# A change to a kernel

A Trainium2 kernel in Tile for eight cores. Each change is traced through the code before it is run; then its result is given, and at the end why.

## The inputs

From the reference program:

~~~python
kernel_name = 'mk_sandwich_d1_jaxref_r4_64e541'
~~~

The reference program's inputs, by name, type and shape, before any split over the cores:

~~~text
L0_attn_x: bfloat16 [2, 2048, 256]
L0_attn_Wq: bfloat16 [256, 256]
L0_attn_Wk: bfloat16 [256, 256]
L0_attn_Wv: bfloat16 [256, 256]
L0_attn_Wo: bfloat16 [256, 256]
L0_attn_q_norm_w: bfloat16 [16]
L0_attn_k_norm_w: bfloat16 [16]
L0_ffn_w1_w: bfloat16 [1024, 256]
L0_ffn_w1_s: bfloat16 [1024]
L0_ffn_w2_w: bfloat16 [1024, 256]
L0_ffn_w2_s: bfloat16 [1024]
L0_ffn_h1_w: bfloat16 [1024, 1024]
L0_ffn_h1_s: bfloat16 [1024]
L0_ffn_h2_w: bfloat16 [1024, 1024]
L0_ffn_h2_s: bfloat16 [1024]
L0_ffn_w3_w: bfloat16 [256, 1024]
L0_ffn_w3_s: bfloat16 [256]
~~~

## The kernel

This version passes the check below.

~~~python
import functools
import numpy as np
import ml_dtypes
import concourse.bass as bass
import concourse.tile as tile
from concourse import mybir
from concourse.libnrt import (
    TRN2_NUM_CORES_PER_NODE,
    PhysicalAddress,
    get_dma_mask_from_physical,
    logical_to_physical_core_id,
)
from concourse.kernels.custom_comms.subchip_allgather import CoreProgram, Write, plan as quad_plan
ACT = mybir.ActivationFunctionType
ALU = mybir.AluOpType
F32 = mybir.dt.float32
BF16 = mybir.dt.bfloat16
T, D, H, HD = 2048, 256, 16, 16
NCH = 4
HID = 1024
ALL8 = ("core_a", "core_b", "hbm")
GROUPS = [list(range(8))]
def input_shard_spec():
    return {
        "L0_attn_x": ("core_a", None, None),
        "L0_ffn_w1_w": (ALL8, None),
        "L0_ffn_w1_s": (ALL8,),
        "L0_ffn_w2_w": (ALL8, None),
        "L0_ffn_w2_s": (ALL8,),
        "L0_ffn_h1_w": (ALL8, None),
        "L0_ffn_h1_s": (ALL8,),
        "L0_ffn_h2_w": (ALL8, None),
        "L0_ffn_h2_s": (ALL8,),
        "L0_ffn_w3_w": (None, ALL8),
    }
@functools.cache
def chip_plan():
    node = TRN2_NUM_CORES_PER_NODE
    phys = [logical_to_physical_core_id(lg, 0, trn_type="TRN2") for lg in range(node)]
    progs = {}
    for lg, ps in enumerate(phys):
        first = lg - lg % 8
        masks = [(pd, get_dma_mask_from_physical(ps, pd)) for pd in phys[first : first + 8]]
        taken, writes = 0, {}
        for pd, mask in sorted(masks, key=lambda m: bin(m[1]).count("1")):
            mine = [e for e in range(16) if (mask & ~taken) >> e & 1][:2]
            assert len(mine) == 2
            engines = sum(1 << e for e in mine)
            taken |= engines
            writes[pd] = Write(pd, engines)
        progs[ps] = CoreProgram(ps, lg % 8, tuple(writes[pd] for pd, _ in masks))
    return tuple(progs[ph] for ph in range(node))
def _tables():
    inv = 1.0 / 10000.0 ** (np.arange(0, HD, 2, dtype=np.float32) / HD)
    fr = np.outer(np.arange(T, dtype=np.float32), inv).astype(np.float32)
    c, s = np.cos(fr), np.sin(fr)
    cos = np.concatenate([c, c], 1)
    sin = np.concatenate([-s, s], 1)
    cs = np.stack([cos, sin], 1)
    cs = cs.reshape(4, 4, 4, 32, 2, HD).transpose(2, 1, 3, 0, 4, 5)
    cs = cs.reshape(4, 128, NCH * 2 * HD)
    key = np.arange(128)[None, None, :]
    q = np.arange(32)[None, :, None] + 32 * np.arange(4)[:, None, None]
    m = np.where(key > q, -30000.0, 0.0)
    m = np.tile(m[:, None], (1, 4, 1, 1)).reshape(4, 128, 128)
    ident = np.eye(128)
    rep = np.tile(np.eye(32)[None, :, None, :], (4, 1, 4, 1)).reshape(128, 128)
    per_core = np.concatenate([cs, m], 2)
    return (
        per_core.astype(np.float32).astype(ml_dtypes.bfloat16),
        np.concatenate([ident, rep], 1).astype(ml_dtypes.bfloat16),
    )
def kernel(tc, ins, outs):
    nc = tc.nc
    x = ins["L0_attn_x"]
    out = outs[0]
    pc_np, id_np = _tables()
    pc_dram = nc.inline_tensor(pc_np, name="per_core_tables")
    id_dram = nc.inline_tensor(id_np, name="ident_tables")
    ET = mybir.EngineType
    pid = nc.sync.partition_id()
    r = nc.sync.snap(pid % 4)
    with tc.sbuf_pool(name="const", bufs=1) as const, tc.sbuf_pool(name="work", bufs=2) as work:
        xt = const.tile([128, NCH, D], BF16, name="xt")
        xv = x[0, :, :].rearrange("(j i r t) d -> r j i t d", j=4, i=4, r=4, t=32)
        tabs = const.tile([128, 128 + 128], BF16, name="tabs")
        idt = const.tile([128, 256], BF16, name="idt")
        for j in range(NCH):
            nc.sync.dma_start(
                out=xt[:, j, :],
                in_=xv[bass.ds(r, 1), j].rearrange("a i t d -> (a i) t d"),
            )
        nc.sync.dma_start(out=tabs[:], in_=pc_dram[bass.ds(r, 1), :, :].rearrange("a p f -> (a p) f"))
        nc.scalar.dma_start(out=idt[:], in_=id_dram[:, :])
        wqkv = const.tile([128, 2, 768], BF16, name="wqkv")
        for n, w in enumerate(("Wq", "Wk", "Wv")):
            nc.scalar.dma_start(
                out=wqkv[:, :, n * 256 : (n + 1) * 256],
                in_=ins["L0_attn_" + w][:, :].rearrange("(k p) o -> p k o", p=128),
            )
        nw = const.tile([128, 2, HD], BF16, name="nw")
        for n, w in enumerate(("q", "k")):
            nc.gpsimd.dma_start(
                out=nw[:, n, :], in_=ins[f"L0_attn_{w}_norm_w"][:].partition_broadcast(128)
            )
        wo = const.tile([128, 2, 256], BF16, name="wo")
        nc.scalar.dma_start(out=wo[:], in_=ins["L0_attn_Wo"][:, :].rearrange("(k p) o -> p k o", p=128))
        wn = const.tile([128, 2816], BF16, name="wn")
        sc = const.tile([128, 6], BF16, name="sc")
        nc.sync.dma_start(out=wn[:, 0:256], in_=ins["L0_ffn_w1_w"][:, :])
        nc.sync.dma_start(out=wn[:, 256:512], in_=ins["L0_ffn_w2_w"][:, :])
        nc.sync.dma_start(out=wn[:, 512:1536], in_=ins["L0_ffn_h1_w"][:, :])
        nc.sync.dma_start(out=wn[:, 1536:2560], in_=ins["L0_ffn_h2_w"][:, :])
        nc.sync.dma_start(
            out=wn[:, 2560:2816].rearrange("p (k o) -> p k o", k=2),
            in_=ins["L0_ffn_w3_w"][:, :].rearrange("(k p) o -> p k o", p=128),
        )
        for n, s in enumerate(("w1", "w2", "h1", "h2")):
            nc.gpsimd.dma_start(out=sc[:, n : n + 1], in_=ins[f"L0_ffn_{s}_s"][:].unsqueeze(1))
        nc.gpsimd.dma_start(out=sc[:, 4:6], in_=ins["L0_ffn_w3_s"][:].rearrange("(k p) -> p k", p=128))
        ident = idt[:, 0:128]
        irep = idt[:, 128:256].rearrange("p (g t) -> p g t", g=4)
        cs = tabs[:, 0:128].rearrange("p (j c d) -> p j c d", j=4, c=2)
        mk = tabs[:, 128:256]
        kr = [const.tile([128, 4, 4, 128], BF16, name=f"kr{j}") for j in range(NCH)]
        kt = [const.tile([128, 4, 4, 4, 32], BF16, name=f"kt{j}") for j in range(NCH)]
        vt = [const.tile([128, 4, H * 17], BF16, name=f"vt{j}") for j in range(NCH)]
        qt = const.tile([128, NCH, 4, 128], BF16, name="qt")
        snd = [const.tile([128, 512 + H * 17], BF16, name=f"snd{j}") for j in range(NCH)]
        qk = [const.tile([128, 2, H, 32], BF16, name=f"qk{j}") for j in range(NCH)]
        rope = const.tile([128, NCH, 2, 2, HD], BF16, name="rope")
        nws = const.tile([128, 2, HD], BF16, name="nws")
        wall = const.tile([128, 8, 2816], BF16, name="wall")
        wsnd = const.tile([128, 2816], BF16, name="wsnd")
        x1 = const.tile([128, NCH, D], F32, name="x1")
        ao = const.tile([128, NCH, D], BF16, name="ao")
        yo = const.tile([128, NCH, D], BF16, name="yo")
        eps6 = const.tile([128, 1], F32, name="eps6")
        eps5 = const.tile([128, 1], F32, name="eps5")
        nc.vector.memset(eps6[:], 1e-6)
        nc.vector.memset(eps5[:], 1e-5)
        nc.vector.tensor_copy(nws[:, :, 0:8], nw[:, :, 8:16])
        nc.vector.tensor_copy(nws[:, :, 8:16], nw[:, :, 0:8])
        for j in range(NCH):
            for n in range(2):
                nc.vector.tensor_mul(rope[:, j, 0, n, :], cs[:, j, 0, :], nw[:, n, :])
                nc.vector.tensor_mul(rope[:, j, 1, n, :], cs[:, j, 1, :], nws[:, n, :])
        for j in range(NCH):
            nc.gpsimd.memset(qk[j][:], 0.0)
            nc.gpsimd.memset(qk[j][:, 1, :, 16:17], 1.0)
            nc.gpsimd.memset(snd[j][:, 512:].rearrange("p (h e) -> p h e", e=17)[:, :, 16:17], 1.0)
        nc.scalar.preload_act_table_set("natural_log_exp_and_others")
        def rstd_of(dst, var, eps, scale=1.0):
            nc.scalar.activation(dst, var, ACT.Ln, bias=eps[:], scale=scale)
            nc.scalar.activation(dst, dst, ACT.Exp, scale=-0.5)
        def layernorm(dst, src, tag):
            st = work.tile([128, 6], F32, name=f"st_{tag}")
            mv = work.tile([128, 2], F32, name=f"mv_{tag}")
            rs = work.tile([128, 1], F32, name=f"rs_{tag}")
            nc.vector.bn_stats(st[:], src)
            nc.vector.bn_aggr(mv[:], st[:])
            rstd_of(rs[:], mv[:, 1:2], eps5)
            nc.vector.tensor_scalar(dst, src, mv[:, 0:1], rs[:], ALU.subtract, ALU.mult)
        with tc.psum_pool(name="ps0", bufs=2) as ps:
            for j in range(NCH):
                xn = work.tile([128, D], BF16, name="xn")
                layernorm(xn[:], xt[:, j, :], "x")
                tp = ps.tile([128, 2, 128], BF16, name="tp")
                for k in range(2):
                    nc.tensor.transpose(tp[:, k, :], xn[:, k * 128 : (k + 1) * 128], ident)
                xnt = work.tile([128, 2, 128], BF16, name="xnt")
                nc.vector.tensor_copy(xnt[:], tp[:])
                uqk = ps.tile([128, 2, H, HD], F32, name="uqk")
                uv = ps.tile([128, H, HD], F32, name="uv")
                for k in range(2):
                    nc.tensor.matmul(uqk[:], xnt[:, k, :], wqkv[:, k, 0:512], start=k == 0, stop=k == 1)
                for k in range(2):
                    nc.tensor.matmul(uv[:], xnt[:, k, :], wqkv[:, k, 512:768], start=k == 0, stop=k == 1)
                nc.vector.tensor_copy(
                    snd[j][:, 512:].rearrange("p (h e) -> p h e", e=17)[:, :, 0:16], uv[:]
                )
                sq = work.tile([128, 2 * H, HD], BF16, name="sq")
                nc.scalar.activation(sq[:], uqk[:].rearrange("p n h d -> p (n h) d"), ACT.Square)
                ss = work.tile([128, 2 * H], F32, name="ss")
                nc.vector.tensor_reduce(ss[:], sq[:], mybir.AxisListType.X, ALU.add)
                rs = work.tile([128, 2 * H], F32, name="rsqk")
                rstd_of(rs[:], ss[:], eps6, scale=1.0 / HD)
                un = work.tile([128, 2, H, HD], BF16, name="un")
                nc.vector.tensor_tensor(
                    un[:].rearrange("p n h d -> p (n h) d"),
                    uqk[:].rearrange("p n h d -> p (n h) d"),
                    rs[:].unsqueeze(2).to_broadcast([128, 2 * H, HD]),
                    ALU.mult,
                )
                t1 = work.tile([128, 2, H, HD], BF16, name="t1")
                t2 = work.tile([128, 2, H, HD], BF16, name="t2")
                for n in range(2):
                    nc.vector.tensor_mul(
                        t1[:, n], un[:, n], rope[:, j, 0, n, :].unsqueeze(1).to_broadcast([128, H, HD])
                    )
                    for hf in range(2):
                        o = slice(hf * 8, hf * 8 + 8)
                        i = slice(8 - hf * 8, 16 - hf * 8)
                        nc.vector.tensor_mul(
                            t2[:, n, :, o],
                            un[:, n, :, i],
                            rope[:, j, 1, n, o].unsqueeze(1).to_broadcast([128, H, 8]),
                        )
                    nc.vector.tensor_add(qk[j][:, n, :, 0:16], t1[:, n], t2[:, n])
                tq = ps.tile([128, 2, 4, 128], BF16, name="tq")
                for n in range(2):
                    for g in range(4):
                        nc.tensor.transpose(
                            tq[:, n, g, :],
                            qk[j][:, n, 4 * g : 4 * g + 4, :].rearrange("p h d -> p (h d)"),
                            ident,
                        )
                nc.vector.tensor_copy(qt[:, j], tq[:, 0])
                nc.vector.tensor_copy(snd[j][:, 0:512], tq[:, 1].rearrange("p g t -> p (g t)"))
            for n, (a, b) in enumerate(((0, 256), (256, 512), (512, 1536), (1536, 2560), (2560, 2688), (2688, 2816))):
                nc.vector.tensor_scalar(
                    wn[:, a:b], wn[:, a:b], sc[:, n : n + 1], 0.5 if n == 1 else 1.0, ALU.mult, ALU.mult
                )
            for b in range(0, 22, 8):
                m = min(8, 22 - b)
                tw = ps.tile([128, 8, 128], BF16, name="tq")
                for q in range(m):
                    nc.tensor.transpose(tw[:, q, :], wn[:, (b + q) * 128 : (b + q + 1) * 128], ident)
                nc.scalar.copy(wsnd[:, b * 128 : (b + m) * 128], tw[:, 0:m, :].rearrange("p a b -> p (a b)"))
        qp = quad_plan(4, 0)
        with tc.collective(replica_groups=GROUPS, shared_outs=[a[:] for a in kr + vt], sems=NCH, stream="kv") as cc:
            for arm in tc.SwitchCoreId([ET.Pool], n=128):
                me = qp[arm.pa.phys]
                o = me.rank
                for j in range(NCH):
                    trs = []
                    for w in me.writes:
                        pa = PhysicalAddress.from_phys(w.dst)
                        dst = lambda ap: bass.Dst(ap, rid=pa.rid, pnc=pa.pnc, write_sem=cc.sems[j].sem)
                        pieces = [([snd[j][:, 0:512]], [dst(kr[j][:, o, :, :].rearrange("p g t -> p (g t)"))])]
                        for i in range(4):
                            pieces.append(
                                (
                                    [snd[j][32 * i : 32 * i + 32, 512:]],
                                    [dst(vt[j][32 * o : 32 * o + 32, i, :])],
                                )
                            )
                        trs.append(bass.RemoteDMATransfer(dma_engine_mask=w.engines, pieces=pieces))
                    cc.remote_dma_fused(trs)
            for j in range(NCH):
                cc.wait_inc(cc.sems[j], 16, acquire=[kr[j][:], vt[j][:]])
        with tc.collective(replica_groups=GROUPS, shared_outs=[wall[:]], sems=1, stream="w") as cc:
            inc = cc.remote_dma_broadcast_einops(
                wall[:], wsnd[:], remote_sem=cc.sems[0], repeat="R p f -> S p R f"
            )
            cc.wait_inc(cc.sems[0], inc, acquire=[wall[:]])
        every = const.tile([128, 2, NCH, 4, D], BF16, name="every")
        xp = chip_plan()
        def gather(chunks, stream):
            with tc.collective(replica_groups=GROUPS, shared_outs=[every[:]], sems=1, stream=stream) as cc:
                for arm in tc.SwitchCoreId([ET.Pool], n=128):
                    me = xp[arm.pa.phys]
                    b, o = me.rank // 4, me.rank % 4
                    trs = []
                    for w in me.writes:
                        pa = PhysicalAddress.from_phys(w.dst)
                        pieces = [
                            (
                                [yo[32 * i : 32 * i + 32, j, :]],
                                [
                                    bass.Dst(
                                        every[32 * o : 32 * o + 32, b, j, i, :],
                                        rid=pa.rid,
                                        pnc=pa.pnc,
                                        write_sem=cc.sems[0].sem,
                                    )
                                ],
                            )
                            for j in chunks
                            for i in range(4)
                        ]
                        trs.append(bass.RemoteDMATransfer(dma_engine_mask=w.engines, pieces=pieces))
                    cc.remote_dma_fused(trs)
                cc.wait_inc(cc.sems[0], 16, acquire=[every[:]])
            for b in range(2):
                for j in chunks:
                    (nc.sync, nc.scalar)[b].dma_start(
                        out=out[b, :, :].rearrange("(j i p) d -> j p i d", j=4, i=4)[j], in_=every[:, b, j]
                    )
        I32 = mybir.dt.int32
        def ln_dve(dst, src, tag):
            st = work.tile([128, 6], F32, name=f"st_{tag}")
            mv = work.tile([128, 2], F32, name=f"mv_{tag}")
            nc.vector.bn_stats(st[:], src)
            nc.vector.bn_aggr(mv[:], st[:])
            v = work.tile([128, 1], F32, name=f"v_{tag}")
            y = work.tile([128, 1], F32, name=f"y_{tag}")
            a = work.tile([128, 1], F32, name=f"a_{tag}")
            nc.vector.tensor_scalar_add(v[:], mv[:, 1:2], 1e-5)
            nc.vector.tensor_scalar(
                y[:].bitcast(I32), v[:].bitcast(I32), -0.5, 1597463007.0, ALU.mult, ALU.add
            )
            for _ in range(3):
                nc.vector.tensor_scalar(a[:], y[:], y[:], v[:], ALU.mult, ALU.mult)
                nc.vector.tensor_scalar(a[:], a[:], -0.5, 1.5, ALU.mult, ALU.add)
                nc.vector.tensor_mul(y[:], y[:], a[:])
            nc.vector.tensor_scalar(dst, src, mv[:, 0:1], y[:], ALU.subtract, ALU.mult)
        with (
            tc.psum_pool(name="ps_s", bufs=2) as pss,
            tc.psum_pool(name="ps_o", bufs=1) as pso,
            tc.psum_pool(name="ps_f", bufs=2) as psf,
            tc.psum_pool(name="ps_m", bufs=1) as psm,
            tc.sbuf_pool(name="pt", bufs=3) as ptp,
            tc.sbuf_pool(name="ffn", bufs=2) as fp,
            tc.manual_schedule(engines={ET.PE, ET.Activation}),
        ):
            acts = {}
            def scores(j, kb, u, pt):
                kj, ki = kb // 4, kb % 4
                lo = 32 * ki if kj == j else 0
                nq = 128 - lo
                s_ps = pss.tile([128, 2, 512], F32, name="s_ps")
                for g in range(4):
                    for b in range(2):
                        rows = slice(64 * u + 32 * b, 64 * u + 32 * b + 32)
                        nc.tensor.matmul(
                            s_ps[:, b, g * nq : (g + 1) * nq],
                            kt[kj][rows, g, ki, :, :].rearrange("p o t -> p (o t)"),
                            qt[rows, j, g, lo:128],
                            start=g == 0,
                            stop=kj != j and g == 3,
                        )
                if kj == j:
                    for b in range(2):
                        rows = slice(64 * u + 32 * b, 64 * u + 32 * b + 32)
                        nc.tensor.matmul(
                            s_ps[:, b, 0 : 4 * nq].rearrange("p (g q) -> p g q", g=4)[:, :, 0:32],
                            mk[rows, :],
                            irep[rows],
                            start=False,
                            stop=True,
                        )
                nc.scalar.activation(
                    pt[:, 2 * u : 2 * u + 2, :, lo:128],
                    s_ps[:, :, 0 : 4 * nq].rearrange("p b (g q) -> p b g q", g=4),
                    ACT.Exp,
                    scale=0.25,
                )
            def values(j, kb, pt, o_ps):
                kj, ki = kb // 4, kb % 4
                last = kb == 4 * j + 3
                for hh in range(4):
                    for g in range(4):
                        h = 4 * g + hh
                        nc.tensor.matmul(
                            o_ps[:, h, :],
                            pt[:, hh, g, :],
                            vt[kj][:, ki, h * 17 : h * 17 + 17],
                            start=kb == 0 and h == 0,
                            stop=last and h == 15,
                        )
                if last:
                    rl = work.tile([128, H], F32, name="rl")
                    nc.vector.reciprocal(rl[:], o_ps[:, :, 16])
                    nc.vector.tensor_tensor(
                        ao[:, j, :].rearrange("p (h d) -> p h d", d=HD),
                        o_ps[:, :, 0:16],
                        rl[:].unsqueeze(2).to_broadcast([128, H, HD]),
                        ALU.mult,
                    )
            def transposed(src, name):
                tp = psm.tile([128, 2, 128], BF16, name="m")
                for k in range(2):
                    nc.tensor.transpose(tp[:, k, :], src[:, k * 128 : (k + 1) * 128], ident)
                dst = work.tile([128, 2, 128], BF16, name=name)
                nc.vector.tensor_copy(dst[:], tp[:])
                return dst
            def project(j):
                aot = transposed(ao[:, j, :], "aot")
                yield
                wo_ps = psm.tile([128, D], F32, name="m")
                for k in range(2):
                    nc.tensor.matmul(wo_ps[:], aot[:, k, :], wo[:, k, :], start=k == 0, stop=k == 1)
                yl = work.tile([128, D], F32, name="yl")
                ln_dve(yl[:], wo_ps[:], "wo")
                nc.vector.tensor_add(x1[:, j, :], yl[:], xt[:, j, :])
                xn = work.tile([128, D], BF16, name="xn2")
                ln_dve(xn[:], x1[:, j, :], "x1")
                yield
                yield
                acts["x", j] = transposed(xn[:], "xnt2")
                yield
            def glu(j):
                xnt = acts["x", j]
                a1 = fp.tile([128, 8, 128], BF16, name="a1")
                for hf in range(2):
                    pp = []
                    for n in range(2):
                        p = psf.tile([128, 4, 128], F32, name="f")
                        for o in range(4):
                            for k in range(2):
                                nc.tensor.matmul(
                                    p[:, o, :],
                                    wall[:, 4 * hf + o, n * 256 + k * 128 : n * 256 + k * 128 + 128],
                                    xnt[:, k, :],
                                    start=k == 0,
                                    stop=k == 1,
                                )
                        if n == 0:
                            th = fp.tile([128, 4, 128], F32, name="th")
                            nc.scalar.activation(th[:], p[:], ACT.Tanh, scale=0.5)
                            sl = fp.tile([128, 4, 128], F32, name="sl")
                            nc.vector.scalar_tensor_tensor(sl[:], th[:], 1.0, p[:], ALU.add, ALU.mult)
                        else:
                            nc.vector.tensor_mul(a1[:, 4 * hf : 4 * hf + 4, :], sl[:], p[:])
                        yield
                acts["a1", j] = a1
            def hidden(j, layer, direct=False):
                src = acts[f"a{layer + 1}", j]
                if direct:
                    dst = fp.tile([128, 8, 128], BF16, name=f"a{layer + 2}")
                else:
                    pre = fp.tile([128, 8, 128], F32, name="pre")
                for hf in range(2):
                    p = psf.tile([128, 4, 128], F32, name="f")
                    for o in range(4):
                        for k in range(8):
                            base = 512 + 1024 * layer + k * 128
                            nc.tensor.matmul(
                                p[:, o, :],
                                wall[:, 4 * hf + o, base : base + 128],
                                src[:, k, :],
                                start=k == 0,
                                stop=k == 7,
                            )
                        if o < 3:
                            yield
                    if direct:
                        nc.scalar.activation(dst[:, 4 * hf : 4 * hf + 4, :], p[:], ACT.Gelu)
                    else:
                        nc.vector.tensor_copy(pre[:, 4 * hf : 4 * hf + 4, :], p[:])
                    yield
                if direct:
                    acts[f"a{layer + 2}", j] = dst
                else:
                    acts["pre", j] = pre
            def gelu(j, layer):
                dst = fp.tile([128, 8, 128], BF16, name=f"a{layer + 2}")
                nc.scalar.activation(dst[:], acts["pre", j][:], ACT.Gelu)
                acts[f"a{layer + 2}", j] = dst
            def down(j):
                a3 = acts["a3", j]
                f_ps = psm.tile([128, D], F32, name="m")
                for k in range(8):
                    nc.tensor.matmul(f_ps[:], a3[:, k, :], wall[:, k, 2560:2816], start=k == 0, stop=k == 7)
                    if k == 3:
                        yield
                yl = work.tile([128, D], F32, name="yl2")
                ln_dve(yl[:], f_ps[:], "f")
                nc.vector.tensor_add(yo[:, j, :], yl[:], x1[:, j, :])
                yield
            def window(*what):
                for j, layer in what:
                    gelu(j, layer)
                yield
            def chain(*gens):
                for g in gens:
                    yield from g
            def attend(j, filler, pieces):
                nb = 4 * (j + 1)
                o_ps = pso.tile([128, H, 17], F32, name="o_ps")
                pts = {}
                done = 0
                for kb in range(nb + 1):
                    if kb < nb:
                        pt = pts[kb] = ptp.tile([128, 4, 4, 128], BF16, name="pt")
                        lo = 32 * (kb % 4) if kb // 4 == j else 0
                        if lo:
                            nc.gpsimd.memset(pt[:, :, :, 0:lo], 0.0)
                        scores(j, kb, 0, pt)
                        scores(j, kb, 1, pt)
                    if kb > 0:
                        values(j, kb - 1, pts.pop(kb - 1), o_ps)
                    want = pieces * (kb + 1) // (nb + 1)
                    while done < want:
                        if next(filler, "end") == "end":
                            break
                        done += 1
            def rest(filler):
                for _ in filler:
                    pass
            for j in range(NCH):
                for g in range(4):
                    (nc.vector if j < 2 else nc.gpsimd).tensor_copy(
                        kt[j][:, g].rearrange("p i o t -> p o i t"),
                        kr[j][:, :, g, :].rearrange("p o (i t) -> p o i t", i=4),
                    )
            attend(0, iter(()), 0)
            f = chain(project(0), glu(0), hidden(0, 0), window((0, 0)))
            attend(1, f, 17)
            rest(f)
            f = chain(project(1), hidden(0, 1), glu(1), hidden(1, 0), window((0, 1), (1, 0)))
            attend(2, f, 25)
            rest(f)
            f = chain(
                project(2), down(0), hidden(1, 1), glu(2), hidden(2, 0), window((1, 1), (2, 0)), down(1)
            )
            attend(3, f, 29)
            rest(f)
            p3, h2 = project(3), hidden(2, 1)
            for _ in p3:
                for _ in range(2):
                    next(h2, None)
            rest(h2)
            rest(glu(3))
            gelu(2, 1)
            rest(chain(hidden(3, 0, True), down(2), hidden(3, 1, True), down(3)))
        gather((0, 1, 2), "o1")
        gather((3,), "o2")
~~~

## The check

Each version is built for the chip and then run in the instruction-level simulator with its race detector on. The run must end, and the outputs must be finite and agree with the reference within bounds. A version can fail by a data race, a semaphore race, a deadlock, NaN or inf, wrong values, a read of memory that it has not written, or a refusal by the build. The simulator fills memory that was never written with NaN and refuses most reads of bytes that still belong to an earlier tile. Tile gives a tile its slot at its first write; tiles of one tag take their slots in the order in which the code first writes them, while other ready work may be reordered; a deadlock over slots is found when the kernel is built.

## Change 1, to the kernel above

~~~diff
--- before.py
+++ after.py
@@ -254,10 +254,10 @@
                 wall[:], wsnd[:], remote_sem=cc.sems[0], repeat="R p f -> S p R f"
             )
             cc.wait_inc(cc.sems[0], inc, acquire=[wall[:]])
-        every = const.tile([128, 2, NCH, 4, D], BF16, name="every")
+        every = [const.tile([128, 2, 4, D], BF16, name=f"every{j}") for j in range(NCH)]
         xp = chip_plan()
         def gather(chunks, stream):
-            with tc.collective(replica_groups=GROUPS, shared_outs=[every[:]], sems=1, stream=stream) as cc:
+            with tc.collective(replica_groups=GROUPS, shared_outs=[every[j][:] for j in chunks], sems=1, stream=stream) as cc:
                 for arm in tc.SwitchCoreId([ET.Pool], n=128):
                     me = xp[arm.pa.phys]
                     b, o = me.rank // 4, me.rank % 4
@@ -269,7 +269,7 @@
                                 [yo[32 * i : 32 * i + 32, j, :]],
                                 [
                                     bass.Dst(
-                                        every[32 * o : 32 * o + 32, b, j, i, :],
+                                        every[j][32 * o : 32 * o + 32, b, i, :],
                                         rid=pa.rid,
                                         pnc=pa.pnc,
                                         write_sem=cc.sems[0].sem,
@@ -281,11 +281,11 @@
                         ]
                         trs.append(bass.RemoteDMATransfer(dma_engine_mask=w.engines, pieces=pieces))
                     cc.remote_dma_fused(trs)
-                cc.wait_inc(cc.sems[0], 16, acquire=[every[:]])
+                cc.wait_inc(cc.sems[0], 16, acquire=[every[j][:] for j in chunks])
             for b in range(2):
                 for j in chunks:
                     (nc.sync, nc.scalar)[b].dma_start(
-                        out=out[b, :, :].rearrange("(j i p) d -> j p i d", j=4, i=4)[j], in_=every[:, b, j]
+                        out=out[b, :, :].rearrange("(j i p) d -> j p i d", j=4, i=4)[j], in_=every[j][:, b]
                     )
         I32 = mybir.dt.int32
         def ln_dve(dst, src, tag):
@@ -293,17 +293,18 @@
             mv = work.tile([128, 2], F32, name=f"mv_{tag}")
             nc.vector.bn_stats(st[:], src)
             nc.vector.bn_aggr(mv[:], st[:])
+            c = 0.703952253
+            sv = 1.0 / (0.5 * c**3) ** 2
             v = work.tile([128, 1], F32, name=f"v_{tag}")
             y = work.tile([128, 1], F32, name=f"y_{tag}")
             a = work.tile([128, 1], F32, name=f"a_{tag}")
-            nc.vector.tensor_scalar_add(v[:], mv[:, 1:2], 1e-5)
+            nc.vector.tensor_scalar(v[:], mv[:, 1:2], sv, sv * 1e-5, ALU.mult, ALU.add)
             nc.vector.tensor_scalar(
-                y[:].bitcast(I32), v[:].bitcast(I32), -0.5, 1597463007.0, ALU.mult, ALU.add
+                y[:].bitcast(I32), v[:].bitcast(I32), -0.5, float(0x5F1FFFF9), ALU.mult, ALU.add
             )
-            for _ in range(3):
-                nc.vector.tensor_scalar(a[:], y[:], y[:], v[:], ALU.mult, ALU.mult)
-                nc.vector.tensor_scalar(a[:], a[:], -0.5, 1.5, ALU.mult, ALU.add)
-                nc.vector.tensor_mul(y[:], y[:], a[:])
+            for k in (2.38924456, 3.0 / c**2):
+                nc.vector.scalar_tensor_tensor(a[:], y[:], v[:], y[:], ALU.mult, ALU.mult)
+                nc.vector.scalar_tensor_tensor(y[:], a[:], k, y[:], ALU.subtract, ALU.mult)
             nc.vector.tensor_scalar(dst, src, mv[:, 0:1], y[:], ALU.subtract, ALU.mult)
         with (
             tc.psum_pool(name="ps_s", bufs=2) as pss,
@@ -453,8 +454,6 @@
                 f_ps = psm.tile([128, D], F32, name="m")
                 for k in range(8):
                     nc.tensor.matmul(f_ps[:], a3[:, k, :], wall[:, k, 2560:2816], start=k == 0, stop=k == 7)
-                    if k == 3:
-                        yield
                 yl = work.tile([128, D], F32, name="yl2")
                 ln_dve(yl[:], f_ps[:], "f")
                 nc.vector.tensor_add(yo[:, j, :], yl[:], x1[:, j, :])
@@ -466,26 +465,35 @@
             def chain(*gens):
                 for g in gens:
                     yield from g
-            def attend(j, filler, pieces):
+            blocks = [(j, kb) for j in range(NCH) for kb in range(4 * (j + 1))]
+            o_tiles = {}
+            def block_values(n, pts):
+                j, kb = blocks[n]
+                if kb == 0:
+                    o_tiles[j] = pso.tile([128, H, 17], F32, name="o_ps")
+                values(j, kb, pts.pop(n), o_tiles[j])
+            def attend(j, filler, pieces, aux, pts):
                 nb = 4 * (j + 1)
-                o_ps = pso.tile([128, H, 17], F32, name="o_ps")
-                pts = {}
                 done = 0
-                for kb in range(nb + 1):
-                    if kb < nb:
-                        pt = pts[kb] = ptp.tile([128, 4, 4, 128], BF16, name="pt")
-                        lo = 32 * (kb % 4) if kb // 4 == j else 0
-                        if lo:
-                            nc.gpsimd.memset(pt[:, :, :, 0:lo], 0.0)
-                        scores(j, kb, 0, pt)
-                        scores(j, kb, 1, pt)
-                    if kb > 0:
-                        values(j, kb - 1, pts.pop(kb - 1), o_ps)
-                    want = pieces * (kb + 1) // (nb + 1)
-                    while done < want:
-                        if next(filler, "end") == "end":
-                            break
+                for kb in range(nb):
+                    n = blocks.index((j, kb))
+                    pt = pts[n] = ptp.tile([128, 4, 4, 128], BF16, name="pt")
+                    lo = 32 * (kb % 4) if kb // 4 == j else 0
+                    if lo:
+                        nc.gpsimd.memset(pt[:, :, :, 0:lo], 0.0)
+                    scores(j, kb, 0, pt)
+                    scores(j, kb, 1, pt)
+                    if n > 0:
+                        block_values(n - 1, pts)
+                    if kb:
+                        next(aux, None)
+                    want = pieces * (kb + 1) // nb
+                    while done < want and next(filler, "end") != "end":
                         done += 1
+            def wait_for(gen, steps):
+                for _ in range(steps):
+                    yield
+                rest(gen)
             def rest(filler):
                 for _ in filler:
                     pass
@@ -495,19 +503,23 @@
                         kt[j][:, g].rearrange("p i o t -> p o i t"),
                         kr[j][:, :, g, :].rearrange("p o (i t) -> p o i t", i=4),
                     )
-            attend(0, iter(()), 0)
-            f = chain(project(0), glu(0), hidden(0, 0), window((0, 0)))
-            attend(1, f, 17)
-            rest(f)
-            f = chain(project(1), hidden(0, 1), glu(1), hidden(1, 0), window((0, 1), (1, 0)))
-            attend(2, f, 25)
-            rest(f)
-            f = chain(
-                project(2), down(0), hidden(1, 1), glu(2), hidden(2, 0), window((1, 1), (2, 0)), down(1)
-            )
-            attend(3, f, 29)
-            rest(f)
+            pts = {}
+            attend(0, iter(()), 0, iter(()), pts)
+            p = project(0)
+            f = chain(wait_for(p, 4), glu(0), hidden(0, 0))
+            attend(1, f, 16, p, pts)
+            rest(chain(f, window((0, 0))))
+            p = project(1)
+            f = chain(hidden(0, 1), glu(1), hidden(1, 0))
+            attend(2, f, 20, p, pts)
+            rest(chain(f, window((0, 1), (1, 0))))
+            p = project(2)
+            f = chain(down(0), hidden(1, 1), glu(2), hidden(2, 0))
+            attend(3, f, 22, p, pts)
+            rest(chain(f, window((1, 1), (2, 0))))
+            block_values(len(blocks) - 1, pts)
             p3, h2 = project(3), hidden(2, 1)
+            rest(down(1))
             for _ in p3:
                 for _ in range(2):
                     next(h2, None)
~~~

### Trace

1. Hunks in order.
 - `every` becomes four tiles `every{j}`, each `[128, 2, 4, D]` BF16. `shared_outs`, the `bass.Dst` index, `acquire` and the output DMA's `in_` follow.
 - `ln_dve`: scaled `v`, new integer constant, two steps of two `scalar_tensor_tensor` in place of three steps of three instructions.
 - `down`: the yield at `k == 3` goes (PSUM tag "m", one slot).
 - `attend` is rewritten: the value block of n-1 crosses chunk borders, with `blocks`, `o_tiles`, a shared `pts`, an `aux` generator and `wait_for`.
 - The driver: `project` moves to `aux`, `window` moves after `attend`, `down(1)` moves next to `project(3)`, and piece counts are 16, 20, 22.

2. `every`: old bytes per partition are 2·4·4·256·2 = 16384; new are 4·4096 = 16384, so space is unchanged. The destination `every[j][32 * o : 32 * o + 32, b, i, :]` is [32, 256], matching `yo[32 * i : 32 * i + 32, j, :]`. Eight senders cover o = 0..3 and b = 0..1, and each sends i = 0..3, so each listed tile is filled whole. The output reads `every[j][:, b]`, [128, 4, 256], the same shape as the `j p i d` slice.

3. Does the split remove a needed order between "o1" and "o2"? Formerly the second call listed all of `every`, so it had to respect the first call's output reads. Now "o1" touches every0..2 and "o2" only every3. Landings, reads and regions of `out` are disjoint. Each call takes its own `sems=1` under its own stream and waits for 16 on that `cc.sems[0]` with `acquire` naming exactly the tiles read. The "kv" and "w" collectives in the same kernel already use separate buffers this way. How semaphores are drawn for a collective is not printed; nothing printed makes the two waits share one.

4. `ln_dve` arithmetic. Let c = 0.703952253 and x = sv·(var+1e-5), with sv = 1/(0.5c³)² ≈ 32.9. The first step gives a = y0·x·y0, then y1 = (a − 2.38924456)·y0, which is negative: −(1/√x)/c approximately. Is the sign lost? Second step: a = x·y1² ≈ 1/c², y2 = (1/c² − 3/c²)·y1 = (−2/c²)·y1 = +2/(c³√x). Since √x = √(var+eps)/(0.5c³), y2 = 1/√(var+eps). Two negations cancel and the scale cancels exactly.

5. Precision: the seed is −0.5·bits + 0x5F1FFFF9, computed through fp32 as before (rounded by up to about 64 units of the bit pattern, a relative error near 1e-5 of a mantissa). The constants are the tuned pair for this seed. The first step leaves under 1e-3 relative error and the second, true Newton on the scaled variable, leaves about 1e-6. BF16 outputs hide that. For x near 33 the bits are about 1.107e9, so the result is about 1.042e9, positive and inside int32.

6. Operands of `scalar_tensor_tensor(a[:], y[:], v[:], y[:], ALU.mult, ALU.mult)`: two SBUF tensors and an fp32 `[128,1]` scalar, all starting at partition 0. The Trainium skill's VectorE page warns about inputs in different start quadrants; here all start in the same one. In-place `y` is element for element. The chain a→y→a is a read-after-write on one engine, which Tile tracks per tile.

7. `attend(0, ...)`: nb = 4. n=0: pt0 and scores, no values. n=1: `block_values(0)` creates o_ps for j=0; n=2, 3 run values 1, 2. pt3 stays in `pts`. `attend(1)`, kb=0, n=4: pt4, scores, then values(3), `last` true, so `ao[:, 0]` is written. At most two pt tiles are live against three slots.

8. Can `project` read `ao` too early? At kb=0 `if kb:` skips `aux`; its first step is at kb=1, after values of the final block. At n=5 `block_values(4)` creates o_ps for j=1 in the single `pso` slot. The reciprocal and the multiply reading the old tile were written in the preceding trip and depend only on finished PE work, so PE's wait ends: no cycle.

9. `attend(1)` filler: want = 2(kb+1). kb=0 and 1 use up `wait_for`'s four yields. At kb=2 the fifth `next` runs `rest(p)`. `p` has had two steps then and is suspended, not executing; it runs out and sets `acts["x", 0]`. `glu(0)` then starts. Later `next(aux, None)` on the spent `p` is harmless. Yields: 4 + 4 + 8 = 16. `acts["pre", 0]` is set only after the last yield; `rest(chain(f, window((0, 0))))` drains `f` first, so `gelu` finds it.

10. `attend(2)`: `project(1)` steps at kb=1..4; the fourth sets `acts["x", 1]`. want = 20(kb+1)//12: 1, 3, 5, 6, 8, 10. `hidden(0,1)` has eight yields, so `glu(1)` begins with call nine, at kb=5. The key exists. `attend(3)`: down 1 and hidden 8, so `glu(2)` begins at call ten; want = 22(kb+1)//16 reaches 9 at kb=6 and 11 at kb=7, again after kb=4. Yields total 21, so call 22 returns "end" and the loop stops; the drained `f` in the following chain is empty.

11. PSUM: s_ps 2×2 banks, o_ps 1088 bytes = 1, "f" 2, "m" 1: eight. Could an "m" tile be split by another "m"? `project` finishes tp or wo_ps within one step, and `down` now has no mid-yield, so no accumulation is open when another "m" is begun. In the tail, `rest(down(1))` ends before `p3` starts; `h2` uses only "f".

12. SBUF slots with two buffers. pre: `window((0, 1), (1, 0))` holds two, both read before hidden(1,1) rewrites. a2: a2_2 takes a2_0's slot after hidden(0,1); a2_3 takes a2_1's after hidden(1,1). a3: a3_2 replaces a3_0 after down(0); a3_3 replaces a3_1, read by `rest(down(1))`, which is in PE order before hidden(3,1). xnt2 for j+1 is written while j's reader is already issued. No wait points forward in the fixed PE or ACT order.

13. Tail: `block_values(len(blocks) - 1, pts)` is n=39 (4+8+12+16 = 40), finds pt39 and writes `ao[:, 3]` before `project(3)` runs. gelu(2,1) follows `rest(h2)`; down(2) and down(3) follow their a3. All four `yo` chunks are written before the gathers. Python names: `rest` is bound before `wait_for` is first advanced, and inner `p` names are local.

14. Weighing: algebra, slots, generator keys and regions all close. The riskiest new access is `project` and the filler sharing "m" while running side by side; it closes on the removed yield in `down`. The remaining doubt is the unseen collective machinery now that "o1" and "o2" share no `every` tile. The forecast is a pass.

Verdict before the run: it passes the check (chance of passing: 87 in 100).

### Result

The version passed the check.

## Why change 1 passed

A near version deadlocked:

~~~text
concourse.bass_interp.DeadlockException: Deadlock detected!
Tile m_2418 (needed by I-2419, InstMatmult from kernel.py::375) is waiting for a slot of tag 'm' (without tag= or offset=, a tile's tag is its name) of pool 'ps_m' (bufs=1); all of that tag's slots are held by m_2375.
If the tiles on a line above must be live at the same time, raise bufs= for their tag or give some of them another tag.
Core 0, ins I-2420, InstMatmult from kernel.py::375 deadlocked waiting for instruction I-2419, InstMatmult from kernel.py::375 to start in instruction I-2420
[cut]
~~~

From that version to this one:

~~~diff
--- before.py
+++ after.py
@@ -455,6 +455,4 @@
                 for k in range(8):
                     nc.tensor.matmul(f_ps[:], a3[:, k, :], wall[:, k, 2560:2816], start=k == 0, stop=k == 7)
-                    if k == 3:
-                        yield
                 yl = work.tile([128, D], F32, name="yl2")
                 ln_dve(yl[:], f_ps[:], "f")
~~~

The weakest place is tag `"m"` of `ps_m`, which has `bufs=1`. The change runs `project` through `aux` beside a filler that contains `down(0)`, and both allocate `"m"` tiles. PE order is fixed by `tc.manual_schedule`.

With `if k == 3: yield` kept, `attend(3)` at kb=0 has want = 22·1//16 = 1. That one filler step allocates `f_ps`, issues k = 0..3 and stops. At kb=1 `next(aux, None)` comes before the filler and starts `project(2)`, whose `transposed` needs the same slot. The matmuls k = 4..7 come later in PE order, and the VectorE reads of `f_ps` depend on them, so the slot cannot be released.

The message says this: m_2418 waits for a slot of 'm', held by m_2375. The numbers fit `tp` of `project(2)` and `f_ps` of `down(0)`, if tiles and instructions are numbered together in code order, as m_2418 beside I-2419 suggests. After `f_ps` the code makes four matmuls, `pt`, two `s_ps` with eight matmuls and one activation each, `o_ps` and sixteen matmuls. That is 42 names, so `tp` is the 43rd, and 2375 + 43 = 2418. I-2419 and I-2420 are then its two transposes, and I-2420 queues behind I-2419.

Without the yield, `down` issues all eight matmuls and the reads of `f_ps` in one step. In the earlier kernel the same yield was safe, because `project(2), down(0)` stood in one `chain` and ran in turn. The rule comes from the message and from the code's `bufs=1`.

On a chip. No chip run of this version is shown, and a pass in the simulator leaves that open.

The trace in hindsight. The forecast was right. Step 11 decided it: with no yield between the first matmul and the last read of `f_ps` in `down`, no "m" tile is open when `project` begins another. The near version differs only there and deadlocks on that tag.

The recounts agree: yields 16, 20 and 21; eight PSUM banks; 40 blocks with n=39 last; 16384 bytes; sv about 32.9.

Step 3 rested on collective machinery that is not printed, and step 5's "tuned pair" on a guess. The pass settles both within the check: the two gathers raised no race, and the two-step root stayed within bounds. Step 11 did not follow the removed yield through kb=0 and kb=1, where it would have blocked.

To carry over. When generators that share a one-slot PSUM tag are moved from one sequential chain to side-by-side stepping under a manual PE order, check that none yields between the first write and the last read of its tile.
